# A change to a kernel

A Trainium2 kernel in raw Bass. Each change is traced through the code before it is run; then its result is given, and at the end why.

## The inputs

From the reference program:

~~~python
kernel_name = 'mk_early_fusion_d1_tok_img1024_r4_9fe0ab'
~~~

The reference program's inputs, by name, type and shape:

~~~text
x: float32 [64, 3, 224, 224]
txt: float32 [64, 32, 256]
L0_tok_W_embed: float32 [768, 256]
L0_tok_b_embed: float32 [256]
L0_tok_pos_embed: float32 [1, 196, 256]
L0_attn_Wq: float32 [256, 256]
L0_attn_Wk: float32 [256, 256]
L0_attn_Wv: float32 [256, 256]
L0_attn_Wo: float32 [256, 256]
L0_attn_bo: float32 [256]
L0_ffn_w_up: float32 [1024, 256]
L0_ffn_w_down: float32 [256, 1024]
~~~

## The kernel

This version passes the check below. Parts that the changes do not touch are left out, as marked.

~~~python
from contextlib import ExitStack
import numpy as np
import concourse.bass as bass
from concourse import mybir
ALU = mybir.AluOpType
ACT = mybir.ActivationFunctionType
AX = mybir.AxisListType
F32 = mybir.dt.float32
F32R = mybir.dt.float32r
F16 = mybir.dt.float16
BF16 = mybir.dt.bfloat16
B, C, SIDE, PATCH = 64, 3, 224, 16
NS = SIDE // PATCH
NPATCH = NS * NS
TXT = 32
S = NPATCH + TXT
R = S // 2
RP1 = NPATCH - R
D, H, HD, FF = 256, 16, 16, 1024
NPAIR = B // 2
T2 = 2 * S
TP = 2 * NPATCH
PROWS = 2 * C * NS
PCOLS = PATCH * SIDE
NFF = FF // 128
NXG = [(0, 5), (5, 10), (10, 14)]
VW = 2 * HD
Q4 = 4
SW = S + R
EPS = 1e-5
RMS_EPS = 1e-8
NEG = -1e30
DENSE = [("mt", 1), ("o", 0), ("o", 1), ("pix", 0), ("pix", 1), ("pix", 2), ("v", 0), ("pix", 3), ("pix", 4),
         ("pix", 5), ("emb", 0), ("x2t", 0), ("x2t", 1), ("up", 0), ("up", 1), ("up", 2), ("up", 3), ("up", 4),
         ("up", 5), ("up", 6), ("up", 7), ("emb", 1), ("ht", 0), ("ht", 1), ("v", 1), ("mt", 0), ("dn", 0),
         ("dn", 1), ("ss", 0), ("xt", 0), ("xt", 1), ("qk", 0), ("qk", 1), ("qk", 2), ("qk", 3), ("spare", 0)]
PER = {"pix": 6, "emb": 2, "up": 8, "o": 2, "ht": 2, "xt": 2, "qk": 4, "v": 2, "ss": 1,
       "dn": 2, "x2t": 2, "mt": 2}
LAG = {"pix": 0, "emb": 0, "ht": 0, "xt": 0, "qk": 0, "v": 1, "o": 3, "x2t": 3, "up": 3,
       "ss": 3, "dn": 3}
MTLAG = (1, 2)
def lag(name, k):
    return MTLAG[k] if name == "mt" else LAG[name]
NDENSE = len(DENSE)
assert NDENSE % 3 == 0
def build(nc, x, txt, w_embed, b_embed, pos, wqkvo, bo, w_upT, w_downT, out):
    with ExitStack() as ctx:
        def sb(name, shape, dt):
            return ctx.enter_context(nc.sbuf_tensor(name, shape, dt))
        def sem(name):
            return ctx.enter_context(nc.semaphore(name))
        ident = sb("ident", [128, 128], F32)
        identb = sb("identb", [128, 128], BF16)
        cmask = sb("cmask", [128, R], BF16)
        onesb = sb("onesb", [128, 2], BF16)
        posb = sb("posb", [R, 2, D], F32)
        borow = sb("borow", [R, D], F32)
        we = [sb("we_hi", [128, 6, D], F32R), sb("we_lo", [128, 6, D], F32R)]
        wa = [sb("wa_hi", [128, 4, 2, D], F32R), sb("wa_lo", [128, 4, 2, D], F32R)]
        wup = sb("wup", [128, 2, FF], BF16)
        wdn = sb("wdn", [128, NFF, D], BF16)
        tern = sb("tern", [128, 8], F32)
        pix = sb("pix", [PROWS, PCOLS], F32)
        pT = [sb("pT_hi", [128, 2, 2 * C * NPATCH], F32R), sb("pT_lo", [128, 2, 2 * C * NPATCH], F32R)]
        hT = sb("hT", [128, 2, TP], F32)
        h = sb("h", [128, 4, 4 * D], F32)
        st1 = sb("st1", [R, 4, 6], F32)
        mv1 = sb("mv1", [R, 4, 2], F32)
        rstd1 = sb("rstd1", [R, 4], F32)
        ve1 = sb("ve1", [R, 4], F32)
        exps = sb("exps", [R, 2, 4], F32)
        aT = [sb("aT_hi", [128, 2, T2], F32R), sb("aT_lo", [128, 2, T2], F32R)]
        ct = [sb("ct_hi", [128, 2, T2], F32R), sb("ct_lo", [128, 2, T2], F32R)]
        qs = sb("qs", [128, 2, 2, T2], F32)
        km = sb("km", [128, 2, 2, 2, T2], F32)
        pmask = sb("pmask", [128, 2], F32)
        tmpm = sb("tmpm", [128, 2, 4], F32)
        selv = sb("selv", [128, Q4], F32)
        tmps = sb("tmps", [128, Q4, 4], F32)
        sel = sb("sel", [128, Q4, R], BF16)
        vp = sb("vp", [R, 2, 4, H // 2, 2, VW], F32)
        ones2 = sb("ones2", [R, 2, VW], F32)
        mx = sb("mx", [R, 2, 2, 4, Q4], F32)
        mr = sb("mr", [R, 2, 2, 4, Q4], F32)
        mp = sb("mp", [R, 2, 2, 4, 32], BF16)
        mT = sb("mT", [128, 2, SW], BF16)
        pr = [sb(f"pr{i}", [R, 4, SW], F32) for i in range(2)]
        rs = sb("rs", [128, 2, S], F32)
        cx = sb("cx", [128, 2, T2], F32)
        xn = sb("xn", [R, 4 * D], F32)
        st2 = sb("st2", [R, 4, 6], F32)
        mv2 = sb("mv2", [R, 4, 2], F32)
        nb1 = sb("nb1", [R, 4], F32)
        nb2 = sb("nb2", [R, 4], F32)
        ve2 = sb("ve2", [R, 2, 4], F32)
        pw2 = sb("pw2", [R, 2, 4], F32)
        rm2 = sb("rm2", [R, 3, 4], F32)
        sc2 = sb("sc2", [R, 4], F32)
        xT2 = [sb("xT2_hi", [128, 2, T2], F16), sb("xT2_lo", [128, 2, T2], F16)]
# ... lines 100 to 109 left out
        dense = ctx.enter_context(nc.psum_tensor("dense", [128, 3, 512], F32))
        score = ctx.enter_context(nc.psum_tensor("score", [128, 4, 512], F32))
        pvps = ctx.enter_context(nc.psum_tensor("pvps", [128, 512], F32))
# ... lines 113 to 119 left out
        v = {n: sem("v_" + n) for n in ["pix", "h", "st1", "mv1", "nb", "ve1", "ve2", "rm2", "sc2", "rms", "cx", "xt", "km",
                                        "max", "m0", "mr", "m1", "m2", "rs", "ones", "ct", "h2", "st2",
                                        "mv2", "nb2", "x2t", "gl", "accl", "ss", "fin", "w"]}
        p = {n: sem("p_" + n) for n in ["mask", "gl", "bo", "rstd1", "pw2", "acc", "ss", "w"]}
        def began(pair):
            return not isinstance(pair, int) or pair >= 0
        def count(per, pair, k):
            return (min(pair, NPAIR - 1) if isinstance(pair, int) else pair) * per + k
        def apart(eng):
            eng.sem_inc(s_apart, 1)
# ... lines 130 to 132 left out
        def live(pair):
            return not isinstance(pair, int) or 0 <= pair < NPAIR
        def emptied(pair, name, k):
            m, back = DENSE.index((name, k)) - 3, 0
            while back < 3:
                if m < 0:
                    m, back = m + NDENSE, back + 1
                other, j = DENSE[m]
                if other != "spare":
                    before = pair + (lag(name, k) - back - lag(other, j))
                    if live(before):
                        if other == "qk":
                            return (v["km"] if j % 2 else a["q"]), count(2, before, j // 2 + 1)
                        return released[other], count(PER[other], before, j + 1)
                m -= 3
            return a["w"], 1
        def columns_of(t, k):
            return (t - 2, k + 3) if k < 5 else (t - 1, k - 5)
# ... lines 151 to 163 left out
        def bank_of(name, k):
            return dense[:, DENSE.index((name, k)) % 3]
        def hi_view(ap2d):
            return ap2d.bitcast(BF16)[:, 1::2]
        def col(blk, b):
            return b * S + blk * R
        def steps(body, eng):
            for t in range(4):
                body(t, t % 4)
            with eng.Fori(4, NPAIR - 4, 4) as i:
                for j in range(4):
                    body(i + j, j)
            for t in range(NPAIR - 4, NPAIR + 3):
                body(t, t % 4)
        block = ctx.enter_context(nc.Block())
        @block.sync
        def _(sp):
            for i, (dst, src) in enumerate([
                    (g[:].rearrange("p a b -> p (a b)")[:, 0:1536], w_embed),
                    (g[:].rearrange("p a b -> p (a b)")[:, 1536:3584], wqkvo),
                    (h[:, 0:2].rearrange("p a b -> p (a b)"), w_upT),
                    (h[:, 2:4].rearrange("p a b -> p (a b)"), w_downT),
                    (posb[:], pos), (brow, b_embed), (borow[:], bo)]):
                sp.dma_start(dst, src).then_inc(s_w, 16)
            xp = x.rearrange("b c (n q) w -> (b c n) (q w)", q=PATCH)
            def load_pixels(pair):
                sp.dma_start(pix[:], xp[bass.ds(pair * PROWS, PROWS), :]).then_inc(s_pix, 16)
            load_pixels(0)
            def store_result(pair, hs, blk):
                if live(pair):
                    sp.wait_ge(v["fin"], count(2, pair, blk + 1))
                    sp.dma_start(out[bass.ds(pair * 2, 2), blk * R:blk * R + R].rearrange("b r d -> r b d"),
                                 h[0:R, hs, 2 * D * blk:2 * D * blk + 2 * D].rearrange(
                                     "p (b d) -> p b d", b=2)).then_inc(s_out, 16)
            def step(t, hs):
                if live(t) and (not isinstance(t, int) or t + 1 < NPAIR):
                    sp.wait_ge(a["ro"], count(2, t, 2))
                    load_pixels(t + 1)
                if live(t):
                    if isinstance(t, int) and t < 4:
                        sp.wait_ge(v["w"], 11)
                        apart(sp)
                    if began(t - 4):
                        sp.wait_ge(s_out, count(32, t - 4, 32))
                    sp.dma_start(h[RP1:R, hs, 2 * D:4 * D].rearrange("p (b d) -> p b d", b=2),
                                 txt[bass.ds(t * 2, 2)].rearrange("b r d -> r b d")).then_inc(s_txt, 16)
                store_result(t - 3, (hs + 1) % 4, 0)
                store_result(t - 3, (hs + 1) % 4, 1)
            steps(step, sp)
            sp.wait_ge(s_out, 32 * NPAIR)
        @block.tensor
        def _(eng):
            def mm(*args, **kw):
                return nc.tensor.matmul(*args, **kw)
            def three(ps, stat, mov, start, stop):
                mm(ps, stat[0], mov[0], start=start, stop=False)
                mm(ps, stat[0], mov[1], start=False, stop=False)
                return mm(ps, stat[1], mov[0], start=False, stop=stop)
            eng.wait_ge(v["w"], 3)
            mm(dense[:, 0, 0:2], onesf, tern[:, 0:2], start=True, stop=True).then_inc(pe["init"], 1)
            eng.wait_ge(p["w"], 6)
            eng.wait_ge(v["w"], 12)
            def pixels(pair, k):
                eng.wait_ge(*emptied(pair, "pix", k))
                ps = bank_of("pix", k)
                ph, (n0, n1) = k // 3, NXG[k % 3]
                if k % 3 == 0:
                    eng.wait_ge(a["ro"], count(2, pair, ph + 1))
                for i, n in enumerate(range(n0, n1)):
                    last = nc.tensor.transpose(ps[:, i * PROWS:(i + 1) * PROWS],
                                               patches[:, ph, n], ident[0:PROWS, 0:PROWS])
                last.then_inc(pe["pix"], 1)
            def embed(pair, m, ph):
                if ph == 0:
                    eng.wait_ge(*emptied(pair, "emb", m))
                eng.wait_ge(v["pix"], count(6, pair, 3 * ph + 3))
                o = bank_of("emb", m)[:, 0:TP].rearrange("p (b n) -> p b n", b=2)
                for c in range(C):
                    mov = [q[:, ph].rearrange("p (b c n) -> p b c n", b=2, c=C)[:, :, c] for q in pT]
                    stat = [w[:, 2 * c + ph, m * 128:m * 128 + 128] for w in we]
                    last = three(o, stat, mov, ph == 0 and c == 0, ph == 1 and c == 2)
                if ph == 1:
                    last.then_inc(pe["emb"], 1)
            def hidden_rows(pair, blk):
                eng.wait_ge(*emptied(pair, "ht", blk))
                ps = bank_of("ht", blk)
                if blk == 0:
                    eng.wait_ge(a["emb"], count(2, pair, 2))
                w = R if blk == 0 else RP1
                for b in range(2):
                    for m in range(2):
                        c0 = b * NPATCH + blk * R
                        last = nc.tensor.transpose(ps[0:w, b * D + m * 128:b * D + m * 128 + 128],
                                                   hT[:, m, c0:c0 + w], ident[:])
                last.then_inc(pe["ht"], 1)
            def to_columns(pair, name, m, src):
                eng.wait_ge(*emptied(pair, name, m))
                ps = bank_of(name, m)
                for blk in range(2):
                    for b in range(2):
                        c0 = (2 * blk + b) * D + m * 128
                        last = nc.tensor.transpose(ps[:, col(blk, b):col(blk, b) + R], src[:, c0:c0 + 128],
                                                   ident[0:R, 0:R])
                last.then_inc(pe[name], 1)
            def queries_keys(pair, k):
                eng.wait_ge(*emptied(pair, "qk", k))
                ps = bank_of("qk", k)
                if k == 0:
                    eng.wait_ge(v["xt"], count(2, pair, 2))
                for c in range(2):
                    last = three(ps[:, 0:T2], [w[:, k % 2, c, (k // 2) * 128:(k // 2) * 128 + 128] for w in wa],
                                 [q[:, c] for q in aT], c == 0, c == 1)
                last.then_inc(pe["qk"], 1)
            def token_product(pair, name, blk, wi):
                eng.wait_ge(*emptied(pair, name, blk))
                ps = bank_of(name, blk)
                src = aT if name == "v" else ct
                for b in range(2):
                    for c in range(2):
                        last = three(ps[0:R, b * D:b * D + D],
                                     [q[:, c, col(blk, b):col(blk, b) + R] for q in src],
                                     [w[:, wi, c] for w in wa], c == 0, c == 1)
                last.then_inc(pe[name], 1)
            def up(pair, m):
                eng.wait_ge(*emptied(pair, "up", m))
                ps = bank_of("up", m)
                if m == 0:
                    eng.wait_ge(v["x2t"], count(2, pair, 2))
                for c in range(2):
                    for i in range(2):
                        last = mm(ps[:, 0:T2], wup[:, c, m * 128:m * 128 + 128], xT2[i][:, c],
                                  start=(c == 0 and i == 0), stop=(c == 1 and i == 1))
                last.then_inc(pe["up"], 1)
            def sum_squares(pair):
                eng.wait_ge(*emptied(pair, "ss", 0))
                ps = bank_of("ss", 0)
                eng.wait_ge(v["accl"], count(1, pair, 1))
                for j in range(4):
                    c0 = col(j // 2, j % 2)
                    mm(ps[0:R, j:j + 1], hi_view(acc[:, c0:c0 + R]), onesb[:, 0:1], start=True, stop=False)
                    last = mm(ps[0:R, j:j + 1], accl[:, c0:c0 + R], onesb[:, 0:1], start=False, stop=True)
                last.then_inc(pe["ss"], 1)
            def down(pair, blk, part):
                if part == 0:
                    eng.wait_ge(*emptied(pair, "dn", blk))
                    if blk == 0:
                        eng.wait_ge(v["gl"], count(5, pair, 5))
                        eng.wait_ge(p["gl"], count(3, pair, 3))
                b = part // 2
                c0 = col(blk, b)
                ps = bank_of("dn", blk)[0:R, b * D:b * D + D]
                for m in range(4 * (part % 2), 4 * (part % 2) + 4):
                    mm(ps, hi_view(g[:, m, c0:c0 + R]), wdn[:, m], start=(m == 0), stop=False)
                    last = mm(ps, gl[:, m, c0:c0 + R], wdn[:, m], start=False, stop=(m == NFF - 1))
                if part == 3:
                    last.then_inc(pe["dn"], 1)
            def quad(i):
                return slice(32 * i, 32 * i + 32)
            def scores_columns(t, u, k):
                pair, q = columns_of(t, k)
                if not live(pair):
                    return
                b, r = divmod(q, 4)
                m, par = divmod(r, 2)
                buf = u if k < 5 else 1 - u
                if r == 0:
                    eng.wait_ge(a["mt"], count(2, pair, b + 1))
                eng.wait_ge(*score_emptied(t, k, True))
                for i in range(4):
                    mm(score[0:R, i, 0:SW], sel[quad(i), r], mT[quad(i), b], start=True, stop=False,
                       skip_group_check=True)
                for kb in range(2):
                    c0 = b * S + kb * R
                    for i in range(4):
                        last = mm(score[0:R, i, kb * S:S + kb * R], km[quad(i), buf, m, par, c0:c0 + R],
                                  qs[quad(i), buf, m, c0:b * S + S], start=False, stop=True,
                                  skip_group_check=True)
                last.then_inc(pe["st"], 1)
            def scores_rows(t, u, k):
                b, r = divmod(k, 4)
                m, par = divmod(r, 2)
                if r % 2 == 0 and b == 0:
                    eng.wait_ge(a["q"], count(2, t - 1, m + 1))
                    eng.wait_ge(v["km"], count(2, t - 1, m + 1))
                eng.wait_ge(*score_emptied(t, k, False))
                for qb in range(2):
                    for i in range(4):
                        mm(score[0:R, i, qb * R:qb * S + R], qs[quad(i), 1 - u, m, b * S + qb * R:b * S + qb * R + R],
                           km[quad(i), 1 - u, m, par, b * S:b * S + R + qb * R], start=True, stop=False,
                           skip_group_check=True)
                for i in range(4):
                    o = score[0:R, i, 0:SW].rearrange("p (x w) -> p x w", w=R)[:, 0:3:2]
                    last = mm(o, identb[0:R, 0:R], cmask[0:R].rearrange("p (o w) -> p o w", o=1).broadcast_to([R, 2, R]),
                              start=False, stop=True, skip_group_check=True)
                last.then_inc(pe["s"], 1)
            def weighted_values(pair, par, gi):
                b, r = divmod(gi, 4)
                eng.wait_ge(p["mask"], count(16, pair, 2 * gi + 2))
                if gi == 0:
                    eng.wait_ge(a["v0"], count(2, pair, 2))
                if gi >= 2 and gi % 2 == 0:
                    eng.wait_ge(v["cx"], count(4, pair, gi // 2))
                elif gi == 0 and began(pair - 1):
                    eng.wait_ge(v["cx"], count(4, pair - 1, 4))
                P_ = pr[gi % 2]
                half = r % 2
                for what in range(2):
                    for kb in range(2):
                        for i in range(4):
                            stat = ones2[:, half] if what else vp[:, par, 2 * kb + b, 4 * (r // 2) + i, half]
                            mov = P_[:, i, kb * S:S + kb * R]
                            last = mm(pvps[quad(i), what * S + kb * R:what * S + S], stat, mov,
                                      start=(half == 0 and what == 0 and kb == 0), stop=(half == 1 and kb == 1),
                                      skip_group_check=True)
                last.then_inc(pe["pv"], 1)
            def maxima_rows(pair, b):
                eng.wait_ge(v["m2"], count(2, pair, b + 1))
                eng.wait_ge(*emptied(pair, "mt", b))
                for qb in range(2):
                    last = nc.tensor.transpose(bank_of("mt", b)[:, 0:256].bitcast(BF16)[:, qb * R:qb * R + R],
                                               mp[:, b, qb].rearrange("p i c -> p (i c)"), identb[0:R, 0:R])
                last.then_inc(pe["mt"], 1)
            def step(t, hs):
                u = hs % 2
                A, Bm, Cc, Dd = live(t), live(t - 1), live(t - 2), live(t - 3)
                for k in range(8):
                    if Bm:
                        scores_rows(t, u, k)
                    if Cc and k == 0:
                        maxima_rows(t - 2, 1)
                    if Dd and k == 0:
                        eng.wait_ge(v["ct"], count(2, t - 3, 2))
                        token_product(t - 3, "o", 0, 3)
                        token_product(t - 3, "o", 1, 3)
                    if Bm and k == 1:
                        token_product(t - 1, "v", 0, 2)
                    if A and k == 1:
                        pixels(t, 3)
                        pixels(t, 4)
# ... lines 403 to 462 left out
        def _(eng):
# ... lines 464 to 481 left out
            def pixels_hi(pair, k):
                n0, n1 = NXG[k % 3]
                eng.wait_ge(pe["pix"], count(6, pair, k + 1))
                if k == 0:
                    if began(pair - 1):
                        eng.wait_ge(pe["emb"], count(2, pair - 1, 2))
                src = bank_of("pix", k)[:, 0:(n1 - n0) * PROWS].rearrange("p (n r) -> p r n", r=PROWS)
                dst = pT[0][:, k // 3].rearrange("p (r n) -> p r n", n=NS)[:, :, n0:n1]
                act(dst, src, ACT.Copy).then_inc(a["pix"], 1)
            def hi_part(name, m, dst, pair):
                eng.wait_ge(pe[name], count(2, pair, m + 1))
                act(dst[:, m], bank_of(name, m)[:, 0:T2], ACT.Copy).then_inc(a[name], 1)
            def exponential(t, k):
                pair, q = columns_of(t, k)
                if not live(pair):
                    return
                if q >= 2:
                    eng.wait_ge(pe["pv"], count(8, pair, q - 1))
                elif began(pair - 1):
                    eng.wait_ge(pe["pv"], count(8, pair - 1, 7 + q))
                eng.wait_ge(pe["st"], count(8, pair, q + 1))
                act(pr[q % 2][:], score[0:R, :, 0:SW], ACT.Exp,
                    scale=float(HD) ** -0.5).then_inc(a["exp"], 1)
            def gelu(pair, m):
                eng.wait_ge(pe["up"], count(8, pair, m + 1))
                if m == 0:
                    if began(pair - 1):
                        eng.wait_ge(pe["dn"], count(2, pair - 1, 2))
                act(g[:, m], bank_of("up", m)[:, 0:T2], ACT.Gelu).then_inc(a["gelu"], 1)
            def square(pair, m):
                eng.wait_ge(a["gelu"], count(8, pair, m + 1))
                if m >= 4:
                    eng.wait_ge(p["acc"], count(7, pair, max(1, m - 4)))
                elif m == 0 and began(pair - 1):
                    eng.wait_ge(p["acc"], count(7, pair - 1, 7))
                act(sq[:, m % 4], g[:, m], ACT.Square).then_inc(a["sq"], 1)
            def queries(pair, u, m):
                eng.wait_ge(pe["qk"], count(4, pair, 2 * m + 1))
                if began(pair - 2):
                    eng.wait_ge(pe["st"], count(8, pair - 2, 8))
                act(qs[:, u, m], bank_of("qk", 2 * m)[:, 0:T2], ACT.Copy).then_inc(a["q"], 1)
            def value_rows(pair, u, blk):
                eng.wait_ge(pe["v"], count(2, pair, blk + 1))
                if blk == 0 and began(pair - 2):
                    eng.wait_ge(pe["pv"], count(8, pair - 2, 8))
                dst = vp[:, u, 2 * blk:2 * blk + 2].rearrange("p b e w (y c) -> p (b e) (w y) c", y=2)[:, :, 0:4:3]
                act(dst, bank_of("v", blk)[0:R, 0:2 * D].rearrange("p (e w c) -> p e w c", w=2, c=HD),
                    ACT.Copy).then_inc(a["v0"], 1)
            def normalized(src, dst, scale, bias, s_out_, s_bias, pair):
                eng.wait_ge(s_bias, count(1, pair, 1))
                for j in range(4):
                    act(dst[:, j * D:j * D + D], src[:, j * D:j * D + D], ACT.Identity,
                        bias=bias[:, j:j + 1], scale=scale[:, j:j + 1]).then_inc(s_out_, 1)
            def maxima(pair, b):
                eng.wait_ge(pe["mt"], count(2, pair, b + 1))
                if began(pair - 1):
                    eng.wait_ge(pe["st"], count(8, pair - 1, 4 * b + 4))
                ps = bank_of("mt", b)[:, 0:256].bitcast(BF16)
                act(mT[:, b, 0:S], ps[:, 0:S], ACT.Copy)
                act(mT[:, b, S:SW], ps[:, R:S], ACT.Copy).then_inc(a["mt"], 1)
            def hidden_columns(pair, m):
                eng.wait_ge(pe["emb"], count(2, pair, m + 1))
                if m == 0 and began(pair - 1):
                    eng.wait_ge(pe["ht"], count(2, pair - 1, 2))
                act(hT[:, m], bank_of("emb", m)[:, 0:TP], ACT.Copy).then_inc(a["emb"], 1)
# ... lines 547 to 587 left out
                            eng.wait_ge(pe["x2t"], count(2, t - 3, 2))
                        normalized(h[0:R, hs], xn, rstd1[:], nb1, a["xn"], v["nb"], t)
                    exponential(t, k)
                    if A and k == 0:
                        pixels_hi(t, 0)
                        pixels_hi(t, 1)
                        pixels_hi(t, 2)
                    if Dd and k == 1:
                        if began(t - 4):
                            eng.wait_ge(pe["x2t"], count(2, t - 4, 2))
                        eng.wait_ge(pe["xt"], count(2, t - 1, 2))
                        normalized(h[0:R, (hs + 1) % 4], xn, sc2[:], nb2, a["xn2"], v["nb2"], t - 3)
                    if Dd and k == 3:
                        square(t - 3, 4)
                        square(t - 3, 5)
                    if Bm and k == 4:
                        maxima(t - 1, 0)
                    if Dd and k == 4:
                        square(t - 3, 6)
                        square(t - 3, 7)
                    if A and k == 6:
                        if began(t - 1):
                            eng.wait_ge(pe["v"], count(2, t - 1, 2))
                        hi_part("xt", 0, aT[0], t)
                        hi_part("xt", 1, aT[0], t)
                        queries(t, u, 0)
                    if A and k == 7:
                        queries(t, u, 1)
                    if following and k in (6, 7):
                        reorder(t + 1, k - 6)
            steps(step, eng)
        @block.vector
        def _(eng):
            tt, ts = nc.vector.tensor_tensor, nc.vector.tensor_scalar
            gf = g[:].rearrange("p a b -> p (a b)")
            hf, h2f = [h[:, i:i + 2].rearrange("p a b -> p (a b)") for i in (0, 2)]
            eng.memset(onesb[:], 1.0)
            for i, e in enumerate((-0.5, 0.5)):
                eng.memset(exps[:, i], e)
            eng.memset(mp[:].rearrange("p b q i c -> p (b q i c)"), 0.0)
            eng.memset(vp[:].rearrange("p u j e w c -> p (u j e w c)"), 0.0)
            eng.memset(ones2[:].rearrange("p w c -> p (w c)"), 0.0).then_inc(v["ones"], 1)
            eng.wait_ge(v["ones"], 1)
            eng.memset(ones2[:].rearrange("p w (y c) -> p (w y) c", y=2)[:, 0:4:3], 1.0)
            eng.memset(onesf, 1.0).then_inc(v["w"], 1)
            eng.wait_ge(p["w"], 6)
            nc.vector.tensor_reduce(tmpm[:], ident[:].rearrange("p (i y d) -> p y i d", i=4, y=2), AX.X,
                                    ALU.add).then_inc(v["ones"], 1)
            nc.vector.tensor_reduce(tmps[:], ident[:].rearrange("p (i c r) -> p r i c", i=4, r=Q4)[:, :, :, 0:3], AX.X,
                                    ALU.add).then_inc(v["ones"], 1)
            eng.wait_ge(v["ones"], 3)
            nc.vector.tensor_reduce(pmask[:], tmpm[:], AX.X, ALU.add).then_inc(v["ones"], 1)
            nc.vector.tensor_reduce(selv[:], tmps[:], AX.X, ALU.add).then_inc(v["ones"], 1)
            eng.wait_ge(v["ones"], 5)
            nc.vector.tensor_copy(sel[:], selv[:].rearrange("p (r o) -> p r o", o=1).broadcast_to([128, Q4, R]))
            eng.wait_ge(s_w, 16 * 7)
            nc.vector.tensor_reduce(tern[:, 0:1], hf, AX.X, ALU.add, apply_absolute_value=True).then_inc(v["w"], 1)
            nc.vector.tensor_reduce(tern[:, 1:2], h2f, AX.X, ALU.add, apply_absolute_value=True).then_inc(v["w"], 1)
            eng.wait_ge(pe["init"], 1)
            ts(tern[:, 2:4], dense[:, 0, 0:2], 0.5 / (D * FF), None, ALU.mult).then_inc(v["w"], 1)
            ts(tern[:, 4:6], dense[:, 0, 0:2], -0.5 / (D * FF), None, ALU.mult).then_inc(v["w"], 1)
            eng.wait_ge(v["w"], 5)
            for i, (src, dst) in enumerate(((hf, wup[:].rearrange("p a b -> p (a b)")),
                                            (h2f, wdn[:].rearrange("p a b -> p (a b)")))):
                below = gf[:, 0:2048]
                if i == 0:
                    eng.wait_ge(a["w"], 2)
                    tt(we[1][:].rearrange("p a b -> p (a b)"), gf[:, 0:1536],
                       we[0][:].bitcast(F32).rearrange("p a b -> p (a b)"), ALU.subtract).then_inc(v["w"], 1)
                    tt(wa[1][:].rearrange("p a b c -> p (a b c)"), gf[:, 1536:3584],
                       wa[0][:].bitcast(F32).rearrange("p a b c -> p (a b c)"), ALU.subtract).then_inc(v["w"], 1)
                    eng.wait_ge(v["w"], 7)
                else:
                    eng.wait_ge(v["w"], 9)
                ts(below, src, tern[:, 4 + i:5 + i], None, ALU.is_lt).then_inc(v["w"], 1)
                if i == 0:
                    eng.wait_ge(v["w"], 8)
                else:
                    eng.wait_ge(v["w"], 10)
                nc.vector.scalar_tensor_tensor(out=dst, in0=src, scalar=tern[:, 2 + i:3 + i], in1=below,
                                               op0=ALU.is_gt, op1=ALU.subtract).then_inc(v["w"], 1)
            tt(posb[:], posb[:], brow.rearrange("p (o d) -> p o d", o=1).broadcast_to([R, 2, D]),
               ALU.add).then_inc(v["w"], 1)
            eng.wait_ge(v["w"], 12)
            def pixels_lo(pair, k):
                n0, n1 = NXG[k % 3]
                eng.wait_ge(a["pix"], count(6, pair, k + 1))
                src = bank_of("pix", k)[:, 0:(n1 - n0) * PROWS].rearrange("p (n r) -> p r n", r=PROWS)
                hi, lo = [q[:, k // 3].rearrange("p (r n) -> p r n", n=NS)[:, :, n0:n1] for q in
                          (pT[0][:].bitcast(F32), pT[1])]
                tt(lo, src, hi, ALU.subtract).then_inc(v["pix"], 1)
            def lo_part(name, m, hi, lo, pair):
                eng.wait_ge(a[name], count(2, pair, m + 1))
                tt(lo[:, m], bank_of(name, m)[:, 0:T2], hi[:, m], ALU.subtract).then_inc(v[name], 1)
            def collect(pair, k):
                b, c = divmod(k, 2)
                eng.wait_ge(pe["pv"], count(8, pair, 2 * k + 2))
                nc.vector.reciprocal(rs[:, k % 2], pvps[:, S:2 * S]).then_inc(v["rs"], 1)
                eng.wait_ge(v["rs"], count(4, pair, k + 1))
                tt(cx[:, c, b * S:b * S + S], pvps[:, 0:S], rs[:, k % 2], ALU.mult).then_inc(v["cx"], 1)
            def context_lo(pair, c):
                eng.wait_ge(a["ct"], count(2, pair, c + 1))
                tt(ct[1][:, c], cx[:, c], ct[0][:, c].bitcast(F32), ALU.subtract).then_inc(v["ct"], 1)
            def gelu_lo(pair, m):
                eng.wait_ge(a["gelu"], count(8, pair, m + 1))
                if m == 1:
                    if began(pair - 1):
                        eng.wait_ge(pe["dn"], count(2, pair - 1, 2))
                tt(gl[:, m], g[:, m], hi_view(g[:, m]), ALU.subtract).then_inc(v["gl"], 1)
            def residual(pair, hs, blk):
                eng.wait_ge(pe["o"], count(2, pair, blk + 1))
                if blk == 0:
                    eng.wait_ge(p["bo"], count(4, pair, 4))
                w = slice(2 * D * blk, 2 * D * blk + 2 * D)
                tt(h[0:R, hs, w], bank_of("o", blk)[0:R, 0:2 * D], h[0:R, hs, w], ALU.add).then_inc(v["h2"], 1)
            def moments(src, st, mv, s_st, s_mv, pair):
                for j in range(4):
                    eng.bn_stats(st[:, j], src[:, j * D:j * D + D]).then_inc(s_st, 1)
                eng.wait_ge(s_st, count(4, pair, 4))
                apart(eng)
                for j in range(4):
                    eng.bn_aggr(mv[:, j], st[:, j]).then_inc(s_mv, 1)
            def maxima_unit(pair, k):
                b, r = divmod(k, 4)
                eng.wait_ge(pe["s"], count(8, pair, k + 1))
                if k % 4 == 0 and began(pair - 1):
                    eng.wait_ge(v["m2"], count(2, pair - 1, b + 1))
                nc.vector.tensor_reduce(mx[:, b, 0, :, r], score[0:R, :, 0:R], AX.X, ALU.max)
                nc.vector.tensor_reduce(mx[:, b, 1, :, r], score[0:R, :, R:SW], AX.X,
                                        ALU.max).then_inc(v["max"], 1)
            def maxima_parts(pair, b):
# ... lines 719 to 724 left out
                eng.wait_ge(v["m0"], count(2, pair, b + 1))
                nc.vector.scalar_tensor_tensor(out=rest, in0=top, scalar=-1.0, in1=part[0],
                                               op0=ALU.mult, op1=ALU.subtract).then_inc(v["mr"], 1)
                eng.wait_ge(v["mr"], count(2, pair, b + 1))
                nc.vector.tensor_copy(part[1], rest).then_inc(v["m1"], 1)
                eng.wait_ge(v["m1"], count(2, pair, b + 1))
                tt(part[2], rest, part[1], ALU.subtract).then_inc(v["m2"], 1)
            def hidden(pair, hs, blk):
                eng.wait_ge(pe["ht"], count(2, pair, blk + 1))
                if blk == 0:
                    if began(pair - 4):
                        eng.wait_ge(s_out, count(32, pair - 4, 32))
                w = R if blk == 0 else RP1
                tt(h[0:w, hs, 2 * D * blk:2 * D * blk + 2 * D].rearrange("p (b d) -> p b d", b=2),
                   bank_of("ht", blk)[0:w].rearrange("p (b d) -> p b d", b=2),
                   posb[0:w, blk].rearrange("p (o d) -> p o d", o=1).broadcast_to([w, 2, D]),
                   ALU.add).then_inc(v["h"], 1)
            def keys(pair, u, m):
                eng.wait_ge(pe["qk"], count(4, pair, 2 * m + 2))
                if began(pair - 2):
                    eng.wait_ge(pe["st"], count(8, pair - 2, 8))
                for par in range(2):
                    last = ts(km[:, u, m, par], bank_of("qk", 2 * m + 1)[:, 0:T2], pmask[:, par:par + 1], None,
                              ALU.mult)
                last.then_inc(v["km"], 1)
            def bias_of(mv, rstd, nb, s_nb):
                nc.vector.scalar_tensor_tensor(out=nb[:], in0=mv[:, :, 0:1].rearrange("p j o -> p (j o)"),
                                               scalar=-1.0, in1=rstd, op0=ALU.mult,
                                               op1=ALU.mult).then_inc(s_nb, 1)
            def scale_of(pair):
                eng.wait_ge(p["pw2"], count(1, pair, 1))
                tt(rm2[:, 0], pw2[:, 0], pw2[:, 1], ALU.mult).then_inc(v["rm2"], 1)
                eng.wait_ge(v["rm2"], count(3, pair, 1))
                ts(rm2[:, 1], rm2[:, 0], RMS_EPS, None, ALU.add).then_inc(v["rm2"], 1)
                eng.wait_ge(v["rm2"], count(3, pair, 2))
                nc.vector.reciprocal(rm2[:, 2], rm2[:, 1]).then_inc(v["rm2"], 1)
                eng.wait_ge(v["rm2"], count(3, pair, 3))
                if began(pair - 1):
# ... lines 763 to 766 left out
            def rms_of(pair):
                eng.wait_ge(p["ss"], count(1, pair, 1))
                ts(ssq[:, 3], ssq[:, 1], RMS_EPS, None, ALU.add).then_inc(v["rms"], 1)
                eng.wait_ge(v["rms"], count(2, pair, 1))
                nc.vector.reciprocal(ssq[:, 2], ssq[:, 3]).then_inc(v["rms"], 1)
                eng.wait_ge(v["rms"], count(2, pair, 2))
            def final(pair, hs, blk):
                eng.wait_ge(pe["dn"], count(2, pair, blk + 1))
                if blk == 0:
                    rms_of(pair)
                for b in range(2):
                    w = slice((2 * blk + b) * D, (2 * blk + b + 1) * D)
                    last = nc.vector.scalar_tensor_tensor(
                        out=h[0:R, hs, w], in0=bank_of("dn", blk)[0:R, b * D:b * D + D],
                        scalar=ssq[:, 2, 2 * blk + b:2 * blk + b + 1], in1=h[0:R, hs, w],
                        op0=ALU.mult, op1=ALU.add)
                last.then_inc(v["fin"], 1)
            def step(t, hs):
                u = hs % 2
                A, Bm, Cc, Dd = live(t), live(t - 1), live(t - 2), live(t - 3)
                for k in range(8):
# ... lines 788 to 791 left out
                    if Dd and k == 0:
# ... lines 793 to 801 left out
                        var = mv2[:, :, 1:2].rearrange("p j o -> p (j o)")
                        ts(ve2[:, 0], var, EPS, None, ALU.add)
                        nc.vector.tensor_copy(ve2[:, 1], var).then_inc(v["ve2"], 1)
                    if A and k == 0:
                        pixels_lo(t, 0)
# ... lines 807 to 827 left out
                    if A and k == 4:
                        eng.wait_ge(v["h"], count(2, t, 2))
                        eng.wait_ge(s_txt, count(16, t, 16))
                        if began(t - 1):
                            eng.wait_ge(v["nb"], count(1, t - 1, 1))
                        moments(h[0:R, hs], st1, mv1, v["st1"], v["mv1"], t)
                        eng.wait_ge(v["mv1"], count(4, t, 4))
                        if began(t - 1):
                            eng.wait_ge(p["rstd1"], count(1, t - 1, 1))
                        ts(ve1[:], mv1[:, :, 1:2].rearrange("p j o -> p (j o)"), EPS, None,
                           ALU.add).then_inc(v["ve1"], 1)
                    if A and k == 5:
                        eng.wait_ge(p["rstd1"], count(1, t, 1))
                        if began(t - 1):
                            eng.wait_ge(a["xn"], count(4, t - 1, 4))
                        bias_of(mv1, rstd1[:], nb1, v["nb"])
                    if Dd and k == 5:
                        eng.wait_ge(p["acc"], count(7, t - 3, 7))
                        if began(t - 4):
                            eng.wait_ge(pe["ss"], count(1, t - 4, 1))
                        tt(accl[:], acc[:], hi_view(acc[:]), ALU.subtract).then_inc(v["accl"], 1)
                    if Dd and k == 6:
                        eng.wait_ge(pe["ss"], count(1, t - 3, 1))
                        if began(t - 4):
                            eng.wait_ge(p["ss"], count(1, t - 4, 1))
                        ts(ssq[:, 0], bank_of("ss", 0)[0:R, 0:4], 1.0 / FF, None, ALU.mult).then_inc(v["ss"], 1)
                        final(t - 3, (hs + 1) % 4, 0)
                        final(t - 3, (hs + 1) % 4, 1)
                    if A and k == 6:
                        lo_part("xt", 0, aT[0][:].bitcast(F32), aT[1], t)
                        lo_part("xt", 1, aT[0][:].bitcast(F32), aT[1], t)
                    if Cc and k == 6:
                        context_lo(t - 2, 0)
                        context_lo(t - 2, 1)
                    if A and k == 7:
                        keys(t, u, 0)
                        keys(t, u, 1)
                    pair, gi = (t - 2, k + 2) if k < 6 else (t - 1, k - 6)
                    if live(pair) and gi % 2 == 1:
                        collect(pair, gi // 2)
            steps(step, eng)
        @block.gpsimd
        def _(eng):
            tt, ts = nc.gpsimd.tensor_tensor, nc.gpsimd.tensor_scalar
            for idn in (ident, identb):
                eng.memset(idn[:], 0.0).then_inc(p["w"], 1)
            eng.memset(cmask[:], 0.0).then_inc(p["w"], 1)
            eng.wait_ge(p["w"], 3)
            for idn in (ident, identb):
                nc.gpsimd.affine_select(out=idn[:], in_=idn[:], compare_op=ALU.not_equal, fill=1.0, base=0,
                                        pattern=[[-1, 128]], channel_multiplier=1).then_inc(p["w"], 1)
            nc.gpsimd.affine_select(out=cmask[:], in_=cmask[:], compare_op=ALU.is_ge, fill=NEG, base=0,
                                    pattern=[[-1, R]], channel_multiplier=1).then_inc(p["w"], 1)
            eng.wait_ge(v["w"], 1)
            def causal(pair, gi):
                eng.wait_ge(a["exp"], count(8, pair, gi + 1))
                apart(eng)
                for c0 in (0, S):
                    blocks = pr[gi % 2][:, :, c0:c0 + R]
                    nc.gpsimd.affine_select(out=blocks, in_=blocks, compare_op=ALU.is_ge, fill=0.0, base=0,
                                            pattern=[[0, 4], [1, R]], channel_multiplier=-1).then_inc(p["mask"], 1)
            def gelu_lo(pair, m):
                eng.wait_ge(a["gelu"], count(8, pair, m + 1))
                if m == 0:
                    if began(pair - 1):
                        eng.wait_ge(pe["dn"], count(2, pair - 1, 2))
                tt(gl[:, m], g[:, m], hi_view(g[:, m]), ALU.subtract).then_inc(p["gl"], 1)
            def accumulate(pair, m):
                eng.wait_ge(a["sq"], count(8, pair, m + 1))
                if m == 1:
                    if began(pair - 1):
                        eng.wait_ge(pe["ss"], count(1, pair - 1, 1))
                    if began(pair - 1):
                        eng.wait_ge(v["accl"], count(1, pair - 1, 1))
                else:
                    eng.wait_ge(p["acc"], count(7, pair, m - 1))
                tt(acc[:], sq[:, 0] if m == 1 else acc[:], sq[:, m % 4], ALU.add).then_inc(p["acc"], 1)
            def step(t, hs):
                A, Dd = live(t), live(t - 3)
                for k in range(8):
                    if Dd and k == 1:
                        eng.wait_ge(v["ve2"], count(1, t - 3, 1))
                        if began(t - 4):
                            eng.wait_ge(v["sc2"], count(1, t - 4, 1))
                        tt(pw2[:], ve2[:], exps[:], ALU.pow).then_inc(p["pw2"], 1)
                    if Dd and k == 3:
                        gelu_lo(t - 3, 0)
                        gelu_lo(t - 3, 2)
                        gelu_lo(t - 3, 4)
                        accumulate(t - 3, 1)
                        accumulate(t - 3, 2)
                    if Dd and k == 4:
                        accumulate(t - 3, 4)
                        accumulate(t - 3, 5)
                    if Dd and k == 6:
                        eng.wait_ge(v["ss"], count(1, t - 3, 1))
                        if began(t - 4):
                            eng.wait_ge(v["rms"], count(2, t - 4, 2))
# ... lines 926 to 939 left out
                    if A and k in (6, 7):
                        if k == 6:
                            eng.wait_ge(a["xn"], count(4, t, 4))
                        for j in (2 * k - 12, 2 * k - 11):
                            tt(h[0:R, hs, j * D:j * D + D], h[0:R, hs, j * D:j * D + D], borow[:],
                               ALU.add).then_inc(p["bo"], 1)
            steps(step, eng)
def kernel(x, txt, L0_tok_W_embed, L0_tok_b_embed, L0_tok_pos_embed, L0_attn_Wq, L0_attn_Wk,
# ... lines 948 to 950 left out
    def contiguous(z):
        return np.ascontiguousarray(z)
# ... lines 953 to 960 left out
    arrays = {
        "x": contiguous(np.asarray(x)), "txt": contiguous(np.asarray(txt)), "w_embed": contiguous(we),
        "b_embed": contiguous(np.broadcast_to(np.asarray(L0_tok_b_embed), (R, D))),
        "pos": contiguous(pos), "wqkvo": contiguous(wqkvo),
        "bo": contiguous(np.broadcast_to(np.asarray(L0_attn_bo), (R, D))),
        "w_upT": contiguous(w_upT), "w_downT": contiguous(w_downT),
    }
    nc = bacc.Bacc("TRN2", target_bir_lowering=False, num_devices=1)
    args = [nc.dram_tensor(n, z.shape, mybir.dt.from_np(z.dtype), kind="ExternalInput").ap()
            for n, z in arrays.items()]
    out = nc.dram_tensor("out", (B, S, D), F32, kind="ExternalOutput").ap()
# ... lines 972 to 975 left out
~~~

## The check

Each version is built for the chip and then run in the instruction-level simulator with its race detector on. The run must end, and the outputs must be finite and agree with the reference within bounds. A version can fail by a data race, a semaphore race, a deadlock, NaN or inf, wrong values, a read of memory that it has not written, or a refusal by the build. The simulator fills memory that was never written with NaN and refuses most reads of bytes that still belong to an earlier tile.

## Change 1, to the kernel above

~~~diff
--- before.py
+++ after.py
@@ -51,7 +51,9 @@
             return ctx.enter_context(nc.semaphore(name))
         ident = sb("ident", [128, 128], F32)
         identb = sb("identb", [128, 128], BF16)
-        cmask = sb("cmask", [128, R], BF16)
+        idm = sb("idm", [128, 4, R], BF16)
+        cmask = sb("cmask", [128, 4, R], BF16)
+        fold = sb("fold", [128, 32], F32)
         onesb = sb("onesb", [128, 2], BF16)
         posb = sb("posb", [R, 2, D], F32)
         borow = sb("borow", [R, D], F32)
@@ -221,7 +223,7 @@
                 return mm(ps, stat[1], mov[0], start=False, stop=stop)
             eng.wait_ge(v["w"], 3)
             mm(dense[:, 0, 0:2], onesf, tern[:, 0:2], start=True, stop=True).then_inc(pe["init"], 1)
-            eng.wait_ge(p["w"], 6)
+            eng.wait_ge(p["w"], 9)
             eng.wait_ge(v["w"], 12)
             def pixels(pair, k):
                 eng.wait_ge(*emptied(pair, "pix", k))
@@ -351,10 +353,12 @@
                         mm(score[0:R, i, qb * R:qb * S + R], qs[quad(i), 1 - u, m, b * S + qb * R:b * S + qb * R + R],
                            km[quad(i), 1 - u, m, par, b * S:b * S + R + qb * R], start=True, stop=False,
                            skip_group_check=True)
-                for i in range(4):
-                    o = score[0:R, i, 0:SW].rearrange("p (x w) -> p x w", w=R)[:, 0:3:2]
-                    last = mm(o, identb[0:R, 0:R], cmask[0:R].rearrange("p (o w) -> p o w", o=1).broadcast_to([R, 2, R]),
-                              start=False, stop=True, skip_group_check=True)
+                for j in range(4):
+                    for i in range(4):
+                        o = score[0:R, i, 0:SW].rearrange("p (x w) -> p x w", w=R)[:, 0:3:2, 32 * j:R]
+                        above = cmask[quad(i), j, 32 * j:R].rearrange("p (o w) -> p o w", o=1)
+                        last = mm(o, idm[quad(i), j], above.broadcast_to([32, 2, R - 32 * j]),
+                                  start=False, stop=True, skip_group_check=True)
                 last.then_inc(pe["s"], 1)
             def weighted_values(pair, par, gi):
                 b, r = divmod(gi, 4)
@@ -630,15 +634,21 @@
             eng.wait_ge(v["ones"], 1)
             eng.memset(ones2[:].rearrange("p w (y c) -> p (w y) c", y=2)[:, 0:4:3], 1.0)
             eng.memset(onesf, 1.0).then_inc(v["w"], 1)
-            eng.wait_ge(p["w"], 6)
+            eng.wait_ge(p["w"], 9)
             nc.vector.tensor_reduce(tmpm[:], ident[:].rearrange("p (i y d) -> p y i d", i=4, y=2), AX.X,
                                     ALU.add).then_inc(v["ones"], 1)
             nc.vector.tensor_reduce(tmps[:], ident[:].rearrange("p (i c r) -> p r i c", i=4, r=Q4)[:, :, :, 0:3], AX.X,
                                     ALU.add).then_inc(v["ones"], 1)
-            eng.wait_ge(v["ones"], 3)
+            nc.vector.tensor_reduce(fold[:], ident[:].rearrange("p (i c) -> p c i", i=4), AX.X,
+                                    ALU.add).then_inc(v["ones"], 1)
+            eng.memset(idm[:].rearrange("p j w -> p (j w)"), 0.0).then_inc(v["ones"], 1)
+            eng.wait_ge(v["ones"], 5)
+            for j in range(4):
+                w = min(32, R - 32 * j)
+                nc.vector.tensor_copy(idm[:, j, 32 * j:32 * j + w], fold[:, 0:w])
             nc.vector.tensor_reduce(pmask[:], tmpm[:], AX.X, ALU.add).then_inc(v["ones"], 1)
             nc.vector.tensor_reduce(selv[:], tmps[:], AX.X, ALU.add).then_inc(v["ones"], 1)
-            eng.wait_ge(v["ones"], 5)
+            eng.wait_ge(v["ones"], 7)
             nc.vector.tensor_copy(sel[:], selv[:].rearrange("p (r o) -> p r o", o=1).broadcast_to([128, Q4, R]))
             eng.wait_ge(s_w, 16 * 7)
             nc.vector.tensor_reduce(tern[:, 0:1], hf, AX.X, ALU.add, apply_absolute_value=True).then_inc(v["w"], 1)
@@ -871,13 +881,16 @@
             tt, ts = nc.gpsimd.tensor_tensor, nc.gpsimd.tensor_scalar
             for idn in (ident, identb):
                 eng.memset(idn[:], 0.0).then_inc(p["w"], 1)
-            eng.memset(cmask[:], 0.0).then_inc(p["w"], 1)
+            eng.memset(cmask[:].rearrange("p j w -> p (j w)"), 0.0).then_inc(p["w"], 1)
             eng.wait_ge(p["w"], 3)
             for idn in (ident, identb):
                 nc.gpsimd.affine_select(out=idn[:], in_=idn[:], compare_op=ALU.not_equal, fill=1.0, base=0,
                                         pattern=[[-1, 128]], channel_multiplier=1).then_inc(p["w"], 1)
-            nc.gpsimd.affine_select(out=cmask[:], in_=cmask[:], compare_op=ALU.is_ge, fill=NEG, base=0,
-                                    pattern=[[-1, R]], channel_multiplier=1).then_inc(p["w"], 1)
+            for i in range(4):
+                eng.wait_ge(p["w"], 5 + i)
+                rows = cmask[32 * i:32 * i + 32]
+                nc.gpsimd.affine_select(out=rows, in_=rows, compare_op=ALU.is_ge, fill=NEG, base=0,
+                                        pattern=[[32, 4], [-1, R]], channel_multiplier=1).then_inc(p["w"], 1)
             eng.wait_ge(v["w"], 1)
             def causal(pair, gi):
                 eng.wait_ge(a["exp"], count(8, pair, gi + 1))
~~~

### Trace

1. Hunks in order.
 - Allocation: `cmask` grows from [128, R] to [128, 4, R] BF16. `idm` [128, 4, R] BF16 and `fold` [128, 32] F32 are new.
 - Tensor prologue: the wait on `p["w"]` goes from 6 to 9.
 - `scores_rows`: four K=114 mask matmuls become sixteen K=32 ones (j outer, i inner) into the four `score` banks.
 - Vector prologue: `p["w"]` wait becomes 9. There is a new reduce into `fold`, a memset of `idm` and four copies. The `v["ones"]` waits 3 and 5 become 5 and 7.
 - GpSimd prologue: flat memset of `cmask`, then four `affine_select`s on 32 partitions each, with waits `5 + i`.

2. Space. S = 228, R = 114, SW = 342, T2 = 456. Growth per partition is 912 (`idm`) + 684 (`cmask`) + 128 (`fold`) = 1724 bytes. The printed allocations come to about 175.5 KB before the change. Lines 100 to 109 hold `g`, `gl`, `sq`, `acc`, `accl` and `ssq`. Judged from their use, they are about 14592 + 7296 + 7296 + 1824 + 912 plus a little, near 32 KB. The sum is then about 207.5 KB before and 209.2 KB after, against about 208 KiB (about 212,800 bytes) usable. The declarations are left out, so the margin of under 4 KB is an estimate, but no overflow is shown.

3. Count `p["w"]`. Memsets of `ident`, `identb` and `cmask` give 3. The two identity selects give 5. The loop gives 6, 7, 8, 9. `eng.wait_ge(p["w"], 5 + i)` asks for 5, 6, 7, 8, each already issued on that queue, so nothing waits on itself. The total is 9, which both other engines ask for. GpSimd's later wait is `v["w"]` ≥ 1; Vector adds that with `memset(onesf, 1.0)`, before its wait for 9. No cycle forms. Any ScalarE wait on `p["w"]` in lines 464 to 481 is left out; a threshold of 6 would still be reached, with both identities complete.

4. Could a select read `cmask` before the memset lands, with cores skewed? The i = 0 select waits for 5, which includes the memset's increment (third). Later selects touch other partitions and also wait. Closed by `eng.wait_ge(p["w"], 5 + i)`.

5. Count `v["ones"]`. The `ones2` memset gives 1, `tmpm` 2, `tmps` 3, `fold` 4, the `idm` memset 5. `eng.wait_ge(v["ones"], 5)` therefore covers `fold` and the zeroed `idm` before the copies, and `tmpm` and `tmps` before their second reductions. Then `pmask` gives 6 and `selv` 7, and the wait for 7 stands before the `sel` copy. No printed line elsewhere waits on this semaphore.

6. Contents of `fold`: `"p (i c) -> p c i"` with i=4 makes [128, 32, 4]. The sum over i of ident[p, 32i + c] is 1 exactly where c = p mod 32. The output is F32, so no narrow accumulation occurs. The copies put `fold[:, 0:w]` at columns 32j: w = 32, 32, 32, then 114 − 96 = 18. Thus idm[32i + p, j, q] = 1 iff q = 32j + p and q < 114. For j = 3, rows p ≥ 18 stay zero from the memset. Every byte of `idm` is written.

7. Contents of `cmask`: for rows of quadrant i the select evaluates p + 32j − w, with p counted from the start of the operand. It keeps 0 where w ≤ 32j + p and fills NEG beyond. Is p relative to the slice? The Trainium skill does not say. Counted absolutely, quadrants 1 to 3 would be wrong. The four separate calls with one `base=0` fit only the relative reading, while nothing printed proves it. This remains a residual risk.

8. Mask product: for row q = 32J + p only j = J has a one in `idm`, giving NEG where w > q. The other j add 0 × finite = 0. Columns below 32j are skipped, and for rows q ≥ 32j those satisfy w < q, where the mask is zero anyway. So j = 0 over 0:114, j = 1 over 32:114, j = 2 over 64:114 and j = 3 over 96:114 together rebuild the old triangle, for column blocks 0 and 2. Block 1 has no diagonal and is still left alone.

9. Written-bits. In bank i, `qb` = 0 starts at columns 0:114 and `qb` = 1 starts at 114:342. The PSUM page of the Trainium skill says that the second start clears the bits of the whole bank for its quadrants. So the mask over block 0 may overwrite instead of adding. Does splitting it into four alter that? The j = 0 matmul has all 114 output rows and all columns of blocks 0 and 2; it overwrites or adds exactly where the old one did, and sets the bits. The j = 1..3 matmuls then add onto it. The final bytes equal those of the old single mask matmul, whichever case holds; only the maxima, used as softmax shifts, depend on it.

10. Shapes: `o` is [114, 2, 114 − 32j]; the moving operand is [32, 2, 114 − 32j]; the stationary is [32, 114]. N is 228, 164, 100, 36, all within one bank. SBUF operands start at partition 0, 32, 64 or 96, and both operands use the same quadrant. Both are BF16 and the output is fp32. Byte offsets are even for BF16. Legal.

11. Row tiles and collisions. The skill's PSUM page says that writes from two different row tiles of one tiling mode into one bank × quadrant collide. Now bank i receives only row tile i: the `qs`/`km` products use `quad(i)` and so do the masks, as do `sel`/`mT` in `scores_columns`. Four consecutive matmuls go to four banks. The next j in bank i is again row tile i.

12. Completion. `last.then_inc(pe["s"], 1)` sits on j = 3, i = 3. The tensor-engine page of the Trainium skill says matmuls finish in program order even when tiled, so the increment covers all sixteen. `maxima_unit` waits `count(8, pair, k + 1)`. One increment per unit remains, so pair 0, a middle pair and pair 31 keep their counts. `score_emptied` is left out, but its call is unaltered.

13. Visibility of `idm` to TensorE: the copies carry no increment, but later Vector instructions add `v["w"]` up to 12. Vector is strict FIFO with a drain between operations, and several self-waits intervene before `eng.wait_ge(v["w"], 12)` on the tensor side passes. `cmask` is covered by `eng.wait_ge(p["w"], 9)`. No later write touches `idm`, `fold` or `cmask`, so the loop needs no reuse wait.

14. Weighing. No race, cycle or wrong index was found. The riskiest new access is TensorE reading `idm[quad(i), j]`, closed by `eng.wait_ge(v["w"], 12)`. What remains is the partition origin of the sliced select and the partly hidden space total. The forecast is that the check passes.

Verdict before the run: it passes the check (chance of passing: 88 in 100).

### Result

The version passed the check. It also gave the right result on a Trainium2 chip.

## Why change 1 passed

A near version failed with a data race:

~~~text
RaceCondition: Serialization hazard (Pool instruction with Q7 core 2 reading SBUF partitions 32-47 then Pool instruction with Q7 core 0 reading SBUF partitions 32-47): the earlier instruction is Pool instruction #10 and engine Pool is only synchronized with Pool instructions through #7 when the current instruction issues; two Q7 cores both reading, or both writing, the same 16 SBUF partitions at the same time can corrupt data and hang the Pool engine (seen on trn2 hardware). Make the Pool engine wait for the earlier instruction's completion before it issues the current one.
Earlier instruction:
[cut]
~~~

From that version to this one:

~~~diff
--- before.py
+++ after.py
@@ -888,4 +888,5 @@
                                         pattern=[[-1, 128]], channel_multiplier=1).then_inc(p["w"], 1)
             for i in range(4):
+                eng.wait_ge(p["w"], 5 + i)
                 rows = cmask[32 * i:32 * i + 32]
                 nc.gpsimd.affine_select(out=rows, in_=rows, compare_op=ALU.is_ge, fill=NEG, base=0,
~~~

The fragile place is the new GpSimd loop. `rows = cmask[32 * i:32 * i + 32]` starts at partition 32 for i = 1. Pool cores count from the operand's start (settled rule), so core 0 takes partitions 32-47 there. In the preceding selects on `ident` and `identb`, both starting at partition 0, core 2 takes 32-47.

The near version lacks `eng.wait_ge(p["w"], 5 + i)`. Its message names core 2 and then core 0 reading partitions 32-47, with Pool synchronized only through #7. The earlier instruction, #10, is likely the `identb` select and the later one likely the i = 1 select. The i = 0 select uses only partitions 0-31, so it cannot be the core 2 side.

The deciding rule comes from the message: two cores both reading, or both writing, the same 16 partitions must be separated by a completion wait. The GPSIMD page agrees that consecutive Pool instructions are no barrier between cores.

With the line present, the wait for 5 at i = 0 needs both identity selects complete, since three memsets plus two selects give 5. The printed selects of the kernel before the change all start at partition 0, so each core kept its own partitions.

The trace in hindsight. The forecast was right. Step 3's count decided it: the fifth increment comes from the second identity select, so the wait for 5 orders both before the sliced selects. The trace never drew that use from it.

Step 4 asked only whether a select reads `cmask` before its memset lands, which `eng.wait_ge(p["w"], 3)` already orders. It missed the changed core map, and step 14 named `idm` as the riskiest access.

Step 2's total rested on left-out lines, and the build accepted it. Step 7's guess that the select counts partitions from the slice is not tested by the correct result: the scores that take this mask give only the maxima, used as softmax shifts. Step 13 leaned on the drain, which the VectorE page does not accept as a visibility fence.

To carry over. When a full-partition Pool instruction is split into slices starting at other partitions, recount which core serves each 16 partitions from each operand's start, and look for a completion wait after the preceding Pool instructions, even those on other tensors.
